# A change to a kernel

A Trainium2 kernel in raw Bass. Each change is traced through the code before it is run; then its result is given, and at the end why.

## The inputs

The reference program's inputs, by name, type and shape:

~~~text
x: float32 [16, 256, 256]
ctx_768: float32 [16, 120, 192]
L0_attn_in_proj_w: float32 [4, 768, 256]
L0_attn_in_proj_b: float32 [4, 768]
L0_attn_out_proj_w: float32 [4, 256, 256]
L0_attn_out_proj_b: float32 [4, 256]
L0_attn_ffn1_w: float32 [4, 1024, 256]
L0_attn_ffn1_b: float32 [4, 1024]
L0_attn_ffn2_w: float32 [4, 256, 1024]
L0_attn_ffn2_b: float32 [4, 256]
L0_attn_ln1_w: float32 [4, 256]
L0_attn_ln1_b: float32 [4, 256]
L0_attn_ln2_w: float32 [4, 256]
L0_attn_ln2_b: float32 [4, 256]
L0_attn_final_w: float32 [256]
L0_attn_final_b: float32 [256]
L0_xattn_Wq: float32 [256, 256]
L0_xattn_bq: float32 [256]
L0_xattn_Wk: float32 [192, 256]
L0_xattn_bk: float32 [256]
L0_xattn_Wv: float32 [192, 256]
L0_xattn_bv: float32 [256]
L0_xattn_W1: float32 [256, 512]
L0_xattn_b1: float32 [512]
L0_xattn_W2: float32 [512, 256]
L0_xattn_b2: float32 [256]
L0_ffn_W1: float32 [8, 256, 1024]
L0_ffn_b1: float32 [8, 1024]
L0_ffn_W2: float32 [8, 1024, 256]
L0_ffn_b2: float32 [8, 256]
L0_ffn_Wr: float32 [256, 8]
L0_ffn_br: float32 [8]
~~~

## The kernel

This version passes the check below. Parts that the changes do not touch are left out, as marked.

~~~python
from contextlib import ExitStack
import concourse.bass as bass
from concourse import mybir
ALU = mybir.AluOpType
ACT = mybir.ActivationFunctionType
AX = mybir.AxisListType
F32 = mybir.dt.float32
F16 = mybir.dt.float16
BF16 = mybir.dt.bfloat16
P = 128
D = 256
KD = D // P
# ... lines 13 to 15 left out
NG = N_TOK // GT
# ... lines 17 to 31 left out
    def __init__(self, sem, per, unit=1):
        self.sem, self.per, self.unit = sem, per, unit
    def credit(self):
        return self.per * self.unit
    def after(self, n, k=None):
        k = self.per if k is None else k
        return n * (self.per * self.unit) + (self.per + k) * self.unit
# ... lines 39 to 41 left out
    def __init__(self, sem, per, unit=1, spent=None):
        self.sem, self.start = (spent.sem, spent.after(L * NG - 1)) if spent else (sem, 0)
# ... lines 44 to 117 left out
class CrossStart:
    LAG = 5
    NORMS = 3
    SPLITS = ((0, 3 * KD * D), (3 * KD * D, 3 * KD * D + KD * F2), (3 * KD * D + KD * F2, 3 * KD * D + 2 * KD * F2 + KD * E))
    def __init__(self, sb, sem, shared, dram):
# ... lines 123 to 148 left out
        self.rooted = sig("rooted", n + 3 + 3 * NEWTON)
# ... lines 150 to 181 left out
    def joint_root(self, dve, n):
        stats, mean_var, var, square, slope, half, root, rooted = (
            self.stats, self.mean_var, self.var, self.square, self.slope, self.half, self.root, self.rooted)
        for i, g in enumerate((n, n - 1, n - self.LAG)):
# ... lines 186 to 188 left out
        for t in range(self.NORMS * TT):
            dve.bn_aggr(mean_var[:, t, :], stats[:, t, :]).then_inc(rooted.sem, 1)
        k = self.NORMS * TT
        dve.wait_ge(rooted.sem, rooted.after(n, k))
        dve.tensor_scalar(var[:, :], mean_var[:, :, 1], EPS, None, ALU.add).then_inc(rooted.sem, 1)
        dve.wait_ge(rooted.sem, rooted.after(n, k + 1))
        dve.tensor_scalar(half[:, :], var[:, :].bitcast(mybir.dt.int32), 1, None, ALU.logical_shift_right)\
           .then_inc(rooted.sem, 1)
        dve.wait_ge(rooted.sem, rooted.after(n, k + 2))
        dve.tensor_scalar(root[0][:, :].bitcast(mybir.dt.int32), half[:, :], -1.0, float(0x5F3759DF),
                          ALU.mult, ALU.add).then_inc(rooted.sem, 1)
        for i in range(NEWTON):
            k += 3
            y, new = root[i % 2], root[(i + 1) % 2]
            dve.wait_ge(rooted.sem, rooted.after(n, k))
            dve.tensor_tensor(square[:, :], y[:, :], y[:, :], ALU.mult).then_inc(rooted.sem, 1)
            dve.wait_ge(rooted.sem, rooted.after(n, k + 1))
            dve.scalar_tensor_tensor(slope[:, :], square[:, :], -0.5, var[:, :], ALU.mult, ALU.mult)\
               .then_inc(rooted.sem, 1)
            dve.wait_ge(rooted.sem, rooted.after(n, k + 2))
            dve.scalar_tensor_tensor(new[:, :], slope[:, :], 1.5, y[:, :], ALU.add, ALU.mult)\
               .then_inc(rooted.sem, 1)
    def scale_tiles(self, dve, i, n, src, out, done):
        rstd = self.root[NEWTON % 2]
        dve.wait_ge(self.rooted.sem, self.rooted.after(n))
# ... lines 214 to 240 left out
def decoder(nc, sb, sem, psum, shared, dram):
# ... lines 242 to 914 left out
    def _(dve):
        for s in (w_lo, qb_ready, ln1_steps, z1, xl1, mx_in, rd_in, on_in, ol, xo, ln2_steps, z2, xl2, y_x, h_l[1],
                  *start.stats_in, start.rooted, start.zf, start.z1):
# ... lines 918 to 1172 left out
def cross(nc, sb, sem, psum, shared, dram):
# ... lines 1174 to 1229 left out
    def has(n):
        return 0 <= n < NG
# ... lines 1232 to 1243 left out
        before = AT[stage, n, k] - R
# ... lines 1245 to 1693 left out
    def _(dve):
# ... lines 1695 to 1736 left out
        def last_scaled(n):
            start.scale_tiles(dve, 2, n + start.LAG, start.x_tiles(n), start.x_tiles(n), z2)
# ... lines 1739 to 1785 left out
        for n in BODIES:
# ... lines 1787 to 1827 left out
                outputs(n - 1, 3)
            if has(n):
                maxima(n, 2, 1)
            if has(n + 1):
                sum_low(n + 1, 1)
            if has(n - 1):
                outputs_low(n - 1, 0)
                outputs_low(n - 1, 1)
            if has(n):
                maxima(n, 3, 0)
            if has(n - 2):
                last_stats(n - 2)
            if has(n + 2) and n + 2 > 0:
                start.sum_stats(dve, n + 2)
            if has(n):
                maxima(n, 3, 1)
            if 1 < n + 3 < NG + start.LAG:
                start.joint_root(dve, n + 3)
            if has(n - 2):
                last_scaled(n - 2)
            if has(n + 2) and n + 2 > 0:
                sum_scaled(n + 2)
            if has(n + 1):
                maxima(n + 1, 0, 0)
            if n == 0:
                start.outputs_low(dve)
            if has(n - 3):
                router_weights(n - 3)
    @block.gpsimd
    def _(pool):
        for s in (ctx_l, qk_l, h_l, z1b):
            pool.sem_inc(s.sem, s.credit())
        pool.wait_ge(s_const, 16 * 3)
        def add_bias(n):
            pool.wait_ge(z1.sem, z1.after(n))
            pool.tensor_tensor(x[:, bass.ds(n * TT, TT), :], z[1][:, :, :], row["b2"].unsqueeze(1)
                               .to_broadcast([P, TT, D]), ALU.add).then_inc(z1b.sem, 1)
        def context_low(n):
            pool.wait_ge(ctx_h.sem, ctx_h.after(n))
            pool.tensor_tensor(ctx[n % 2][1][:, :, :], ctx32[:, :, :], ctx[n % 2][0][:, :, :], ALU.subtract)\
                .then_inc(ctx_l.sem, 1)
        def hidden_low(n, m):
            pool.wait_ge(h_h.sem, h_h.after(n, m + 1))
            pool.wait_ge(h_f.sem, h_f.after(n, m + 1))
            if m == 0:
                pool.wait_ge(Y_ps.sem, Y_ps.after(n - 1))
            pool.tensor_tensor(hT[1][:, m, :], h32[:, m, :], hT[0][:, m, :], ALU.subtract).then_inc(h_l.sem, 1)
        def first_pair_sum(p):
            if p == 5:
                pool.wait_ge(O_ps.sem, O_ps.after(NG - 1))
                pool.wait_ge(shared["first_x"], 16)
            wait(pool, x_sum, 0, X_SUM[p] - 1)
            if p == 6:
                wait(pool, x_lo[1], 0, 1)
            if p == 4:
                wait(pool, x_lo[0], 0, 2)
            pair_sum(pool, B, p).then_inc(x_sum.sem, 1)
        def first_pair_low(p):
            wait(pool, x_hi, 0, X_AT[p])
            pool.tensor_tensor(xB[1][:, p - 1, :], B[p], xB[0][:, p - 1, :], ALU.subtract)\
                .then_inc(x_lo[0 if p in X_LOW[0] else 1].sem, 1)
        def query_key_low(n, m):
            pool.wait_ge(qk_h.sem, qk_h.after(n, m + 1))
            pool.wait_ge(qk_f.sem, qk_f.after(n, m + 1))
            if m % 2 == 0:
                pool.wait_ge(heads_in[m // 2].sem, heads_in[m // 2].after(n - 1))
            width = GT if m % 2 == 0 else GB * S
            pool.tensor_tensor(QK[1][:, m, 0:width], qk32[:, m % 2, 0:width], QK[0][:, m, 0:width],
                               ALU.subtract).then_inc(qk_l.sem, 1)
        for n in BODIES:
            if has(n) and n > 1:
                start.add_first(pool, n, 0)
            if has(n) and n > 1:
                start.add_first(pool, n, 1)
                start.add_first(pool, n, 2)
            if n == NG + 2:
                first_pair_sum(5)
                first_pair_sum(7)
            if has(n - 3):
                hidden_low(n - 3, 0)
# ... lines 1908 to 1913 stand in the diff
                hidden_low(n - 3, 2)
                hidden_low(n - 3, 3)
            if n == NG + 2:
                for p in (3, 1, 2):
                    first_pair_low(p)
                first_pair_sum(6)
                first_pair_sum(4)
                for p in (5, 7, 6, 4):
                    first_pair_low(p)
            if has(n - 1):
                query_key_low(n - 1, 2)
                query_key_low(n - 1, 3)
            if has(n):
                context_low(n)
    block_ctx.close()
def expert_raw(shared, i):
    return shared["PR"][i].rearrange("p s n -> p (s n)")[:, 0:KD * F]
QUARTER = F // 2
assert QUARTER == GT
def blocks_of(at):
    return {(k, c): at[:, k, c * QUARTER:(c + 1) * QUARTER] for k in range(KD) for c in range(2)}
PRODUCTS = 7
def first_weight_blocks(shared):
    own = blocks_of(expert_raw(shared, 0).rearrange("p (k n) -> p k n", k=KD))
    s3 = shared["PR"][0].rearrange("p s n -> p (s n)")[:, KD * F:KD * F + QUARTER]
    return {1: own[0, 0], 2: own[1, 0], 4: own[1, 1], 5: own[0, 1], 6: own[0, 0], 3: own[1, 0], 7: s3}
def first_weight_sum(engine, A, p):
    out, a, b, op = {7: (A[7], A[1], A[5], ALU.subtract), 5: (A[5], A[5], A[4], ALU.add),
                     6: (A[6], A[5], A[1], ALU.subtract), 3: (A[3], A[2], A[6], ALU.subtract)}[p]
    return engine.tensor_tensor(out, a, b, op)
X_ORDER = (1, 2, 5, 3, 7, 6, 4)
X_AT = {p: i + 1 for i, p in enumerate(X_ORDER)}
X_SUM = {5: 1, 7: 2, 6: 3, 4: 4}
X_LOW = ((1, 2, 5), (3, 7, 6, 4))
def pair_blocks(shared):
    own = blocks_of(shared["stage"])
    t1 = shared["PR"][0].rearrange("p s n -> p (s n)")[:, KD * F + QUARTER:KD * F + 2 * QUARTER]
    return {1: own[0, 0], 2: own[1, 0], 3: own[1, 1], 5: t1, 7: own[0, 1], 6: own[1, 1], 4: own[1, 0]}
def pair_sum(engine, B, p):
    out, a, b = {5: (B[5], B[7], B[1]), 7: (B[7], B[3], B[7]), 6: (B[6], B[3], B[5]), 4: (B[4], B[2], B[6])}[p]
    return engine.tensor_tensor(out, a, b, ALU.subtract)
def first_pair_half(shared, h):
    at = shared["spare"][:, :].bitcast(F16)[:, h * PRODUCTS * GT:(h + 1) * PRODUCTS * GT]
    return at.rearrange("p (i n) -> p i n", i=PRODUCTS)
def expert_half(shared, h):
    at = (shared["QS"], shared["KS"])[h].rearrange("p j n -> p (j n)")[:, 0:PRODUCTS * QUARTER]
    return at.rearrange("p (i n) -> p i n", i=PRODUCTS)
def experts(nc, sb, sem, banks, shared, dram, out):
    x, weight, weight_ws = shared["x"], shared["expert_weight"], shared["expert_weight_ws"]
    HB, YB = banks[0:4], banks[4:8]
    NP, NI = NG // 2, KF // 2
    ROUNDS = E * NP * NI
    PT = 2 * TT
    w1 = [[expert_half(shared, h) for h in range(2)], [sb(f"e_w1_{h}", [P, PRODUCTS, QUARTER], F16) for h in range(2)]]
    w2_even = shared["VS16"].rearrange("p (h k n) -> p h k n", h=2, k=KF)
    w2 = [[w2_even[:, h] for h in range(2)], [sb(f"e_w2_{h}", [P, KF, D], F16) for h in range(2)]]
    w2_raw = expert_raw(shared, 1).rearrange("p (k n) -> p k n", k=KF)
    A = first_weight_blocks(shared)
    stage = shared["stage"]
    B = pair_blocks(shared)
    own_x = [sb(f"e_xB{h}", [P, NP - 1, PRODUCTS, GT], F16) for h in range(2)]
    xB = [[first_pair_half(shared, h), *(own_x[h][:, p] for p in range(NP - 1))] for h in range(2)]
    b1 = sb("e_b1", [P, E, KF], F32)
    b2 = [sb(f"e_b2_{i}", [P, 1, D], F32) for i in range(2)]
    PLACE = ((0, 0), (1, 1), (0, 1), (1, 0))
    h32 = [sb(f"e_h32_{i}", [P, 4, GT], F32) for i in range(2)]
    common = sb("e_common", [P, GT], F32)
    scaled = sb("e_scaled", [P, D], F32)
    hT = [[sb(f"e_hT{i}_{h}", [P, 2, 2 * GT], F16) for h in range(2)] for i in range(2)]
    z = stage.rearrange("p k (a d) -> p (k a) d", d=D)
    stats, mean_var = sb("e_stats", [P, PT, 6], F32), sb("e_mean_var", [P, PT, 2], F32)
    var, square, slope = (sb(f"e_{name}", [P, PT], F32) for name in ("var", "square", "slope"))
    half_bits = sb("e_half_bits", [P, PT], mybir.dt.int32)
    root = [sb(f"e_root{i}", [P, PT], F32) for i in range(2)]
    shift = sb("e_shift", [P, PT], F32)
    def count(name, per, unit=1, of=None):
        return Count(None if of else sem("e_" + name), per, unit, shared["spent"][of] if of else None)
    s_b1, b2_in = sem("e_b1_in"), [count(f"b2_in{i}", 1, 16) for i in range(2)]
    raw_in = [count(f"raw_in{i}", 1, 16) for i in range(2)]
    w_sum, w1_hi, w1_lo = count("w_sum", 4), count("w1_hi", PRODUCTS), count("w1_lo", PRODUCTS)
# ... lines 1994 to 2499 left out
~~~

## The check

Each version is built for the chip and then run in the instruction-level simulator with its race detector on. The run must end, and the outputs must be finite and agree with the reference within bounds. A version can fail by a data race, a semaphore race, a deadlock, NaN or inf, wrong values, a read of memory that it has not written, or a refusal by the build. The simulator fills memory that was never written with NaN and refuses most reads of bytes that still belong to an earlier tile. The race detector takes semaphore waits and drains, with what follows from them, as order. Queue order serves between TensorE's matmuls and transposes, except in the row-tile case below; on another engine it does not order a compute instruction's write after an earlier compute instruction's read, whatever the distance. It also counts as data races, when nothing orders them, two engines on one PSUM bank and 32-partition quadrant, reads included; two matmuls from different row tiles of one tiling mode into one bank and quadrant; and two Pool instructions in which different Q7 cores both read or both write the same 16 partitions, the cores being counted from each operand's start partition. A wait on an engine's compute instruction covers its earlier compute instructions. Most reads of SBUF or PSUM bytes last written under another tensor's name are refused, padding included.

## Change 1, to the kernel above

~~~diff
--- before.py
+++ after.py
@@ -1908,6 +1908,9 @@
             if has(n - 1):
                 query_key_low(n - 1, 0)
                 query_key_low(n - 1, 1)
+            if has(n - 1) and n + 1 < NG + start.LAG:
+                pool.wait_ge(start.rooted.sem, start.rooted.after(n + 1))
+            if has(n - 1):
                 add_bias(n - 1)
             if has(n - 3):
                 hidden_low(n - 3, 1)
~~~

### Trace

1. There is one hunk, in the Pool program of `cross`, between `query_key_low(n - 1, 1)` and `add_bias(n - 1)`. It adds `pool.wait_ge(start.rooted.sem, start.rooted.after(n + 1))` under `has(n - 1) and n + 1 < NG + start.LAG`. The repeated `if has(n - 1):` keeps `add_bias` conditional as before. No buffer, bank, shape or increment changes.

2. Range of the wait. `has(n - 1)` gives n = 1 to NG, so the awaited index n + 1 runs from 2 to NG + 1. With `LAG = 5` the second condition is always true here. DVE calls `start.joint_root(dve, n + 3)` under `1 < n + 3 < NG + start.LAG`, which covers indices 2 to NG + 4. Every awaited index has a producer: index 2 in DVE body -1, a middle index n + 1 in DVE body n - 2, index NG + 1 in DVE body NG - 2.

3. Value of the wait. `after(n)` is `n*per + 2*per` with unit 1, and DVE lists `start.rooted` among the semaphores it credits at its start. With a credit of per, index 0 ends at 2·per, index 2 at 4·per and index NG + 1 at (NG + 3)·per. `joint_root` makes NORMS·TT `bn_aggr` increments, three more, then three per Newton step, matching `sig("rooted", n + 3 + 3 * NEWTON)` if that local n is NORMS·TT (its line is left out). `scale_tiles` waits on the same `after(n)` form, so the target is reachable.

4. Can different increments meet this wait? The printed increments of `rooted` come from DVE alone. After `joint_root(n + 1)`, the calls `last_scaled(n - 4)` and, while `has(n)`, `sum_scaled(n)` follow; `last_scaled` goes through `scale_tiles` with index n + 1, which waits for the full count before the next `bn_aggr`. At n = 1 only `sum_scaled(1)` runs, and its body is left out; by its place it should use index 2. Nothing printed resets the semaphore.

5. Is there a direct cycle through `add_bias`? The wait delays z1b of group n - 1. In DVE body n - 2, `joint_root(n + 1)` stands before `sum_scaled(n)`, the likely next writer of `z[1]`, which would need z1b of group n - 1. The root is therefore issued ahead of that need. `last_stats(n - 4)`, earlier in that body, can need only `add_bias(n - 4)` from Pool body n - 3.

6. Cycle through the statistics? `joint_root(n + 1)` loops over g = n + 1, n, n - 4. Group n is `sum_stats(dve, n)` in DVE body n - 2, and its Pool input would be `add_first(pool, n, 0..2)`, at the top of Pool body n before the new wait. Group n - 4 needs `hidden_low(n - 4, *)`, in Pool body n - 1. Group n + 1 is the first norm; `add_first(n + 1)` is in Pool body n + 1, and if it fed that norm there would be a cycle. The name `zf` and the order of the norms indicate that it adds the first norm's output instead. The bodies of `add_first` and the first statistics are left out.

7. Other DVE work ahead of the root in body n - 2: `maxima(n - 2, 3, *)` needs Q/K low parts of group n - 2, made in Pool body n - 1; `outputs(n - 3, 3)` and `outputs_low(n - 3, *)` belong to still older attention; `sum_low(n - 1, 1)` precedes the Q/K work of group n - 1. `maxima(n - 1, 0, 0)`, which needs Pool body n, stands after the root.

8. Indirect path over TensorE. Held behind the wait are `hidden_low(n - 3, 1..3)`, `query_key_low(n - 1, 2..3)` and `context_low(n)`. A cycle would need TensorE to issue a matmul on one of these before the scores for `maxima(n - 2, 3, 1)`. The TensorE order is left out. Pool has already passed `query_key_low(n - 1, 0)` and `(n - 1, 1)`, whose consumer `maxima(n - 1, 0, 0)` comes just after the root, so the wait sits near the time the root is due anyway.

9. Memory effects. A Pool wait only adds order; `add_bias` keeps its `z1.after(n - 1)` wait and its operands. The Trainium skill's GPSIMD page says successive Pool instructions are no barrier between cores, but no new Pool access is introduced.

10. Weighing up: the only realistic fault is a deadlock through the unseen TensorE order or first statistics. On the printed lines, the riskiest dependence, Pool body n on DVE body n - 2, is closed by `start.joint_root(dve, n + 3)` standing ahead of `sum_scaled(n + 2)` and by `add_first` standing ahead of the wait. The forecast is a pass.

Verdict before the run: it passes the check (chance of passing: 75 in 100).

### Result

The version passed the check. It also gave the right result on a Trainium2 chip.

## Why change 1 passed

A near version deadlocked:

~~~text
DeadlockException: Deadlock detected!
simulate(): machine quiescent with 21 timeline(s) still parked — deadlock:
  Core 0: DVE waits for PL, PL waits for DVE.
  Core 0: DVE is stuck at I-38171 (EventSemaphore, just before kernel.py:216): c_z1b (Sem185) is 1 and must be >= 2. PL I-39483 (TensorTensor, kernel.py:1863) would add 1, but comes 1 instruction after I-39482, where PL is stuck; 7 more instructions would add to it.
  Core 0: PL is stuck at I-39482 (EventSemaphore, just before kernel.py:1863): c_rooted (Sem116) is 96 and must be >= 144. DVE I-38219 (BNStatsAggregate, ke
~~~

From that version to this one:

~~~diff
--- before.py
+++ after.py
@@ -1909,6 +1909,6 @@
                 query_key_low(n - 1, 0)
                 query_key_low(n - 1, 1)
-            if has(n - 1) and 1 < n + 3 < NG + start.LAG:
-                pool.wait_ge(start.rooted.sem, start.rooted.after(n + 3))
+            if has(n - 1) and n + 1 < NG + start.LAG:
+                pool.wait_ge(start.rooted.sem, start.rooted.after(n + 1))
             if has(n - 1):
                 add_bias(n - 1)
~~~

The risk is that Pool waits for a root which DVE can compute only after Pool's own `add_bias`. The near version did that. With `start.rooted.after(n + 3)`, Pool parks at its EventSemaphore I-39482, just before its TensorTensor I-39483, with `c_rooted` at 96 and 144 required. Since `after(n)` is (n + 2)·per, Pool body 1 waits for `after(4)`, which is 6·per = 144, so per = 24, and 96 is `after(2)`. `joint_root` index 2 is therefore complete. DVE is parked on `c_z1b`, 1 of 2, and that increment is I-39483, `add_bias(0)`, directly behind Pool's wait. The DVE site is likely `sum_scaled(1)`, which follows `start.joint_root(dve, n + 3)` in DVE body -1; its body is left out. Index 4 is issued only in DVE body 1.

This version waits for `after(n + 1)`: at n = 1 that is 96, the value already reached in the parked state. In general, index n + 1 is issued in DVE body n - 2, before `sum_scaled(n)` of that same body, which by the message likely asks for `add_bias(n - 1)`. The wait adds only order. The deciding rule comes from the code and the message: a wait must be met by increments issued before the other engine needs what lies behind it. The simulator and the chip run both passed.

The trace in hindsight. The forecast was right. Step 5 decided it: `joint_root(n + 1)` comes "ahead of that need", the very edge that the near version's message shows broken. Step 5's `last_stats(n - 4)` "can need only `add_bias(n - 4)`" holds among the `add_bias` calls, which is that step's question; step 6 adds that group n - 4 also needs `hidden_low(n - 4, *)` in Pool body n - 1, and both precede the new wait. Step 4 is incomplete where it names n = 1 alone: `last_scaled(n - 4)` needs `has(n - 4)`, so at n = 2 and 3 too only `sum_scaled(n)` follows the root. The other indices recount correctly.

Steps 4 to 8 lean on left-out bodies (`sum_scaled`, `add_first`, the TensorE order). The pass settles that no cycle ran through the first statistics or TensorE in this program. The message is consistent with step 4's guess that `sum_scaled(1)` uses index 2, but it does not show that index.

To carry over. When a cross-engine wait is added in a software-pipelined loop, find the body that issues the awaited index and check that nothing before it on that engine needs work queued behind the new wait.
